# A change to a kernel

A Trainium2 kernel in Tile for eight cores. Each change is traced through the code before it is run; then its result is given, and at the end why.

## The inputs

From the reference program:

~~~python
kernel_name = 'mk_adj_resnorm_d4_adj_r2_e7fe7d'
~~~

The reference program's inputs, by name, type and shape, before any split over the cores:

~~~text
x: bfloat16 [2048, 256]
adj: bfloat16 [2048, 2048]
L0_gnn_W_sa: bfloat16 [256, 256]
L0_gnn_a_sa: bfloat16 [1, 512]
L0_gnn_W_gcnb: bfloat16 [256, 256]
L0_gnn_b_gcnb: bfloat16 [256]
L0_gnn_Wa: bfloat16 [1, 512]
L0_gnn_ba: bfloat16 [1]
L0_gnn_Wb: bfloat16 [1, 512]
L0_gnn_bb: bfloat16 [1]
L1_gnn_W: bfloat16 [8, 256, 32]
L1_gnn_b: bfloat16 [8, 32]
L2_gnn_W: bfloat16 [256, 256]
L2_gnn_b: bfloat16 [256]
L3_gnn_W: bfloat16 [256, 256]
L3_gnn_b: bfloat16 [256]
~~~

## The kernel

This version passes the check below. Parts that the changes do not touch are left out, as marked.

~~~python
from concourse import bass, mybir
from concourse.masks import make_identity
BF = mybir.dt.bfloat16
F32 = mybir.dt.float32
ALU = mybir.AluOpType
ACT = mybir.ActivationFunctionType
ENG = mybir.EngineType
C8 = ("core_a", "core_b", "hbm")
EPS = 1e-5
CC = 0.01 / 0.99
def input_shard_spec():
    return {"x": (C8, None), "adj": (C8, None)}
def kernel(tc, ins, outs):
    nc = tc.nc
    ins = {k: v[:] for k, v in ins.items()}
    out = outs[0]
    groups = [list(range(8))]
    with tc.sbuf_pool(name="sb", bufs=1) as sb, tc.psum_pool(name="ps", bufs=1) as ps:
        def S(shape, dt, name, **kw):
            return sb.tile(shape, dt, name=name, **kw)
        xg0 = [S([128, 8, 256], BF, f"xg0_{t}") for t in range(2)]
        srg = S([128, 8, 4], F32, "srg")
        hg = [S([128, 8, 256], BF, f"hg{t}") for t in range(2)]
        xg = [[S([128, 8, 256], BF, f"xg_{l}_{t}") for t in range(2)] for l in range(4)]
        sg = [[S([128, 8, 1], F32, f"sg_{l}_{t}") for t in range(2)] for l in range(3)]
        shared = [a[:] for p in sg for a in p] + [a[:] for a in xg0] + [a[:] for a in hg] + [srg[:]] + [a[:] for p in xg for a in p]
        ones = S([128, 128], BF, "ones")
        nc.vector.memset(ones[:], 1.0)
        nc.scalar.preload_act_table_set("exp_and_others")
        epst = S([128, 1], F32, "epst")
        nc.vector.memset(epst[:], EPS)
        eps4 = S([128, 1], F32, "eps4")
        nc.vector.memset(eps4[:], 4 * EPS)
        four = S([128, 1], BF, "four")
        nc.vector.memset(four[:], 4.0)
        mhalf = S([128, 1], F32, "mhalf")
        nc.vector.memset(mhalf[:], -0.5)
        x_own = S([128, 2, 256], BF, "x_own")
        nc.sync.dma_start(out=x_own[:], in_=ins["x"].rearrange("(t p) d -> p t d", p=128))
        wsa = S([128, 2, 256], BF, "wsa")
        nc.sync.dma_start(out=wsa[:], in_=ins["L0_gnn_W_sa"].rearrange("(h p) e -> p h e", p=128))
        a_row = S([1, 512], BF, "a_row")
        nc.scalar.dma_start(out=a_row[:], in_=ins["L0_gnn_a_sa"])
        wrow = S([8, 128], BF, "wrow")
        adjn = [S([128, 2, 512], BF, f"adjn{g}") for g in range(4)]
        adj_v = ins["adj"].rearrange("(t p) m -> p t m", p=128)
        def adj_ld(eng, g):
            eng.dma_start(out=adjn[g][:], in_=adj_v[:, :, g * 512 : (g + 1) * 512])
        adj_ld(nc.sync, 0)
        adj_ld(nc.sync, 1)
        adj_ld(nc.sync, 2)
        bab = S([128, 2], BF, "bab")
        nc.sync.dma_start(out=bab[:, 0:1], in_=ins["L0_gnn_ba"].partition_broadcast(128))
        nc.sync.dma_start(out=bab[:, 1:2], in_=ins["L0_gnn_bb"].partition_broadcast(128))
        nc.sync.dma_start(out=wrow[0:4, :], in_=ins["L0_gnn_Wa"].rearrange("o (k p) -> (o k) p", p=128))
        nc.sync.dma_start(out=wrow[4:8, :], in_=ins["L0_gnn_Wb"].rearrange("o (k p) -> (o k) p", p=128))
        babf = S([128, 2], F32, "babf")
        wg = S([128, 2, 258], BF, "wg")
        bg = S([128, 256], BF, "bg")
        w1 = S([128, 2, 256], BF, "w1")
        w2n = S([128, 2, 256], BF, "w2n")
        w3n = S([128, 2, 256], BF, "w3n")
        b1 = S([128, 256], BF, "b1")
        b2 = S([128, 256], BF, "b2")
        b3 = S([128, 256], BF, "b3")
        ident = S([128, 128], BF, "ident")
        make_identity(nc, ident[:])
        onesd = S([128, 128], BF, "onesd")
        nc.gpsimd.memset(onesd[:], -1.0 / 256)
        EN = {ENG.PE, ENG.DVE, ENG.Activation, ENG.Pool, ENG.SP}
        with tc.collective(replica_groups=groups, shared_outs=shared, sems=19) as cc, tc.manual_schedule(engines=EN):
            sems = list(cc.sems)
            def bcast(i, dst, src, pat):
                inc = cc.remote_dma_broadcast_einops(dst, src, remote_sem=sems[i], repeat=pat)
                cc.wait_inc(sems[i], inc, acquire=[dst])
            dmy = ps.tile([128, 512], F32, name="dmy", tag="dmy", bufs=1)
            def warm(n, dst=dmy):
                for _ in range(n):
                    nc.tensor.matmul(dst[:], lhsT=ones[:, 0:128], rhs=ones[:, 0:1].to_broadcast([128, 512]), start=True, stop=True, skip_group_check=True)
            def PT(shape, dt, name, tag, bufs):
                return ps.tile(shape, dt, name=name, tag=tag, bufs=bufs)
            aT = S([128, 16, 256], BF, "aT")
            tps = []
            def adj_t(g):
                tp = PT([128, 4, 256], BF, "tp", "tp", 2)
                tps.append(tp)
                for j in range(4):
                    for t in range(2):
                        nc.tensor.transpose(tp[:, j, t * 128 : (t + 1) * 128], adjn[g][:, t, j * 128 : (j + 1) * 128], ident[:])
            def adj_c(eng, g):
                (nc.scalar.copy if eng else nc.vector.tensor_copy)(aT[:, g * 4 : g * 4 + 4, :], tps[g][:])
            warm(5)
            a_ps = PT([128, 512], F32, "a_ps", "y", 2)
            nc.tensor.matmul(a_ps[:], lhsT=ones[0:1, 0:128], rhs=a_row[:], start=True, stop=True)
            xT_ps = PT([128, 2, 256], BF, "xT_ps", "acc1", 1)
            for t in range(2):
                for h in range(2):
                    nc.tensor.transpose(xT_ps[:, h, t * 128 : (t + 1) * 128], x_own[:, t, h * 128 : (h + 1) * 128], ident[:])
            xT = S([128, 2, 256], BF, "xT")
            nc.scalar.copy(xT[:], xT_ps[:])
            bcast(1, xg0[0][:], x_own[:, 0, :], "R p d -> S p R d")
            vf = S([128, 2, 2], F32, "vf")
            junk = S([128, 256], F32, "junk")
            vc = S([128, 2, 1], BF, "vc")
            vl = S([128, 2, 128], BF, "vl")
            def vec(s):
                for h in range(2):
                    nc.vector.scalar_tensor_tensor(
                        out=junk[:], in0=wsa[:, h, :], scalar=1.0, in1=a_ps[:, (1 - s) * 256 : (2 - s) * 256],
                        op0=ALU.mult, op1=ALU.mult, accum_out=vf[:, h, s : s + 1],
                    )
            vec(0)
            nc.vector.tensor_copy(vc[:], vf[:, :, 0:1])
            warm(1)
            adj_t(0)
            sr_ps = PT([128, 2], F32, "sr_ps", "y", 2)
            k = 0
            for t in range(2):
                for h in range(2):
                    nc.tensor.matmul(sr_ps[:, t : t + 1], lhsT=xT[:, h, t * 128 : (t + 1) * 128], rhs=vc[:, h, :], start=(k == 0), stop=(k == 3), skip_group_check=True)
                    k += 1
            sr = S([128, 2, 2], F32, "sr")
            nc.scalar.activation(sr[:, 1, :], sr_ps[:], ACT.Exp, scale=-0.01)
            nc.scalar.activation(sr[:, 0, :], sr_ps[:], ACT.Copy, scale=-1.0)
            adj_ld(nc.scalar, 3)
            bcast(0, srg[:], sr[:].rearrange("p a t -> p (a t)"), "R p f -> S p R f")
            bcast(2, xg0[1][:], x_own[:, 1, :], "R p d -> S p R d")
            nc.gpsimd.memset(wg[0:1, 0, 0:1], 0.0)
            nc.sync.dma_start(out=wg[:, :, 0:256], in_=ins["L0_gnn_W_gcnb"].rearrange("(h p) e -> p h e", p=128))
            nc.sync.dma_start(out=bg[:], in_=ins["L0_gnn_b_gcnb"].partition_broadcast(128))
            for h in range(2):
                nc.sync.dma_start(out=w1[:, h].rearrange("p (h e) -> p h e", h=8), in_=ins["L1_gnn_W"].rearrange("h (k p) e -> k p h e", p=128)[h])
            nc.sync.dma_start(out=b1[:], in_=ins["L1_gnn_b"].rearrange("h e -> (h e)").partition_broadcast(128))
            for h in range(2):
                nc.sync.dma_start(out=w2n[:, h], in_=ins["L2_gnn_W"].rearrange("(h p) e -> p h e", p=128)[:, h])
            for h in range(2):
                nc.sync.dma_start(out=w3n[:, h], in_=ins["L3_gnn_W"].rearrange("(h p) e -> p h e", p=128)[:, h])
            nc.sync.dma_start(out=b2[:], in_=ins["L2_gnn_b"].partition_broadcast(128))
            nc.sync.dma_start(out=b3[:], in_=ins["L3_gnn_b"].partition_broadcast(128))
            vec(1)
            adj_c(0, 0)
            for h in range(2):
                nc.vector.tensor_scalar(vl[:, h, :], ones[:, 0:128], vf[:, h, 1:2], None, op0=ALU.mult)
            adj_t(1)
            adj_c(1, 1)
            h_ps = PT([128, 2, 256], F32, "h_ps", "dmy", 1)
            for t in range(2):
                for h in range(2):
                    nc.tensor.matmul(h_ps[:, t, :], lhsT=xT[:, h, t * 128 : (t + 1) * 128], rhs=wsa[:, h, :], start=(t == 0 and h == 0), stop=(t == 1 and h == 1), skip_group_check=True)
            h_own = S([128, 2, 256], BF, "h_own")
            for t in range(2):
                (nc.scalar.copy if t else nc.vector.tensor_copy)(h_own[:, t, :], h_ps[:, t, :])
                bcast(17 + t, hg[t][:], h_own[:, t, :], "R p d -> S p R d")
            x2 = S([128, 2, 256], BF, "x2")
            for t in range(2):
                nc.gpsimd.tensor_scalar(x2[:, t, :], x_own[:, t, :], 2.0, None, op0=ALU.mult)
            sl_ps = PT([128, 256], F32, "sl_ps", "sl", 1)
            for h in range(2):
                nc.tensor.matmul(sl_ps[:], lhsT=vl[:, h, :], rhs=xT[:, h, :], start=(h == 0), stop=(h == 1))
            accA = [PT([128, 264], F32, f"accA{t}", f"acc{t}", 1) for t in range(2)]
            lhs0 = lambda kk: xg0[kk // 8][:, kk % 8, :]
            def mm(acc, lhs, rhsT, t, ks, first, last):
                for i, (kk, c) in enumerate(ks):
                    for h in range(2):
                        nc.tensor.matmul(
                            acc[:, h * 128 : (h + 1) * 128], lhsT=lhs(kk)[:, h * 128 : (h + 1) * 128], rhs=rhsT[:, c, t * 128 : (t + 1) * 128],
                            start=(first and i == 0 and h == 0), stop=(last and i == len(ks) - 1 and h == 1), skip_group_check=True,
                        )
            KS = [[(t2 * 8 + r, r * 2 + t2) for r in range(8)] for t2 in range(2)]
            for t in range(2):
                mm(accA[t], lhs0, aT, t, KS[0][:2], True, False)
            for t in range(2):
                mm(accA[t], lhs0, aT, t, KS[0][2:4], False, False)
            adj_t(2)
            for t in range(2):
                mm(accA[t], lhs0, aT, t, KS[1][:4], False, False)
            def degrees(a, b):
                for kk in range(a, b):
                    for t in range(2):
                        nc.tensor.matmul(
                            dg_ps[:, t : t + 1], lhsT=aT[:, kk, t * 128 : (t + 1) * 128], rhs=ones[:, 0:1],
                            start=(t == 0 and kk == 0), stop=(t == 1 and kk == 15), skip_group_check=True,
                        )
            vx = S([128, 2, 3], BF, "vx")
            tab = S([128, 2, 2], F32, "tab")
            epn = S([128, 2], F32, "epn")
            eT = S([128, 16, 256], BF, "eT")
            qm = S([128, 16, 256], BF, "qm")
            ex = S([128, 16, 256], BF, "ex")
            def e_exp(a, b):
                for kk in range(a, b):
                    nc.scalar.activation(ex[:, kk, :], sl_ps[:], ACT.Exp, scale=-0.99, bias=srg[:, kk // 2, kk % 2 : kk % 2 + 1])
            def e_qm(a, b):
                for kk in range(a, b):
                    nc.vector.tensor_scalar(qm[:, kk, :], aT[:, kk, :], 0.0, srg[:, kk // 2, 2 + kk % 2 : 3 + kk % 2], op0=ALU.not_equal, op1=ALU.mult)
            def e_min(g, eng=nc.vector, a=None, b=None):
                a, b = (a, b) if b else (g * 4, g * 4 + 4)
                eng.tensor_tensor(eT[:, a:b, :], ex[:, a:b, :], qm[:, a:b, :], op=ALU.min)
            e_exp(0, 14)
            e_qm(0, 5)
            adj_c(0, 2)
            e_qm(5, 8)
            e_min(0)
            e_qm(8, 10)
            mm(accA[0], lhs0, aT, 0, KS[0][4:6] + KS[1][4:6], False, False)
            adj_t(3)
            wr_ps = PT([128, 8], BF, "wr_ps", "y", 2)
            nc.tensor.transpose(wr_ps[:], wrow[:], ident[0:8, 0:8])
            mm(accA[1], lhs0, aT, 1, KS[0][4:6] + KS[1][4:6], False, False)
            accE = [PT([128, 264], F32, f"accE{t}", "tp", 2) for t in range(2)]
            KN = [(t2 * 8 + r, r * 2 + t2) for r in range(8) for t2 in range(2)]
            def mme(t, ks, first=False):
                for i, (kk, c) in enumerate(ks):
                    nc.tensor.matmul(
                        accE[t][:, 0:256], lhsT=eT[:, c, t * 128 : (t + 1) * 128], rhs=hg[kk // 8][:, kk % 8, :],
                        start=(first and i == 0), stop=False, skip_group_check=True,
                    )
            adj_c(0, 3)
            e_qm(10, 12)
            wrs = S([128, 8], BF, "wrs")
            nc.vector.tensor_copy(wrs[:], wr_ps[:])
            wv = wrs[:].rearrange("p (w k) -> p k w", w=2)
            for h in range(2):
                nc.gpsimd.tensor_copy(vx[:, h, 0:2], wv[:, 2 + h])
                nc.gpsimd.tensor_copy(wg[:, h, 256:258], wv[:, h])
            nc.gpsimd.tensor_copy(vx[:, :, 2:3], vf[:, :, 1:2])
            nc.gpsimd.tensor_copy(babf[:], bab[:])
            e_min(1)
            e_qm(12, 16)
            mme(0, [KN[0], KN[2]], True)
            for t in range(2):
                mm(accA[t], lhs0, aT, t, KS[0][6:] + KS[1][6:], False, True)
            def evac(eng, acc, name):
                s = S([128, 256], BF, name, tag="accs", bufs=4)
                if eng == 0:
                    nc.vector.tensor_copy(s[:], acc[:, 0:256])
                else:
                    nc.scalar.copy(s[:], acc[:, 0:256])
                return s
            sm_ps = PT([128, 2, 3], F32, "sm_ps", "y", 2)
            k = 0
            for t in range(2):
                for h in range(2):
                    nc.tensor.matmul(sm_ps[:, t, :], lhsT=xT[:, h, t * 128 : (t + 1) * 128], rhs=vx[:, h, :], start=(k == 0), stop=(k == 3), skip_group_check=True)
                    k += 1
            sA = [None, None]
            for t in range(2):
                sA[t] = evac(1, accA[t], f"sA{t}")
                e_exp(14 + t, 15 + t)
                if t == 0:
                    nc.scalar.activation(epn[:], sm_ps[:, :, 2], ACT.Exp, scale=0.01)
            nc.vector.tensor_tensor(tab[:], sm_ps[:, :, 0:2], babf[:].unsqueeze(1).to_broadcast([128, 2, 2]), op=ALU.add)
            e_min(2)
            deg = S([128, 2], F32, "deg")
            wmn = S([128, 2], F32, "wmn")
            bst = S([128, 6], F32, "bst")
            bmv = S([128, 2], F32, "bmv")
            epd = S([128, 2], F32, "epd")
            nc.gpsimd.tensor_scalar(epn[:], epn[:], 4 * EPS, None, op0=ALU.mult)
            tb = S([128, 2, 256], BF, "tb")
            att = S([128, 2, 2], F32, "att")
            cst = S([128, 2, 2], F32, "cst")
            rc0 = S([128, 2], F32, "rc0")
            rcb = S([128, 2], F32, "rcb")
            yb = [None, None]
            def post_a(t):
                yb[t] = PT([128, 258], F32, f"yb{t}", "y", 2)
                for h in range(2):
                    nc.tensor.matmul(yb[t][:], lhsT=sA[t][:, h * 128 : (h + 1) * 128], rhs=wg[:, h, :], start=(h == 0), stop=(t == 1 and h == 1), skip_group_check=True)
                if t == 0:
                    nc.tensor.matmul(yb[t][:, 0:256], lhsT=ident[:], rhs=bg[:], start=False, stop=True, skip_group_check=True)
            def gate_in(t):
                nc.vector.tensor_tensor(cst[:, t, :], yb[t][:, 256:258], tab[:, t, :], op=ALU.add)
                nc.scalar.activation(att[:, t, :], cst[:, t, :], ACT.Tanh, scale=0.5)
            def gate_c(t):
                nc.vector.tensor_scalar(cst[:, t, :], att[:, t, :], 1.0, 1e-9, op0=ALU.add, op1=ALU.max)
            def gate(t):
                if t:
                    gate_c(t)
                nc.vector.reciprocal(rc0[:, t : t + 1], cst[:, t, 0:1])
                if t == 0:
                    gate_in(1)
                nc.vector.scalar_tensor_tensor(out=rcb[:, t : t + 1], in0=rc0[:, t : t + 1], scalar=0.25, in1=cst[:, t, 1:2], op0=ALU.mult, op1=ALU.mult)
            dn_ps = [PT([128, 1], F32, f"dn_ps{t}", ("sl", "dmy")[t], 1) for t in range(2)]
            dinv = S([128, 2], F32, "dinv")
            ca = S([128, 2], F32, "ca")
            sc = S([128, 2], F32, "sc")
            ybb = S([128, 256], F32, "ybb")
            def den(t, a, b):
                for kk, c in KN[a:b]:
                    nc.tensor.matmul(dn_ps[t][:], lhsT=eT[:, c, t * 128 : (t + 1) * 128], rhs=four[:], start=(c == 0), stop=(c == 15), skip_group_check=True)
            def gate_den(t):
                if t == 1:
                    nc.vector.tensor_tensor(ybb[:], yb[1][:, 0:256], bg[:], op=ALU.add)
                nc.vector.tensor_scalar(sc[:, t : t + 1], dn_ps[t][:], epn[:, t : t + 1], rcb[:, t : t + 1], op0=ALU.add, op1=ALU.mult)
                tbs(t)
            def gate_inv(t, step):
                if step == 0:
                    nc.vector.tensor_scalar(dinv[:, t : t + 1], dn_ps[t][:], epn[:, t : t + 1], rc0[:, t : t + 1], op0=ALU.add, op1=ALU.mult)
                else:
                    nc.vector.reciprocal(ca[:, t : t + 1], dinv[:, t : t + 1])
            def tbs(t):
                nc.scalar.activation(tb[:, t, :], ybb[:] if t else yb[t][:, 0:256], ACT.Copy, scale=sc[:, t : t + 1])
            wn = [w2n, w3n]
            wnc = [S([128, 2, 256], BF, f"wnc{i}") for i in range(2)]
            wst = S([128, 4, 6], F32, "wst")
            wmv = S([128, 4, 2], F32, "wmv")
            def w_mean(step, i, h):
                j = 2 * i + h
                if step == 0:
                    nc.vector.bn_stats(wst[:, j, :], wn[i][:, h, :])
                elif step == 1:
                    nc.vector.bn_aggr(wmv[:, j, :], wst[:, j, :])
                else:
                    (nc.vector if i else nc.gpsimd).tensor_scalar(wnc[i][:, h, :], wn[i][:, h, :], wmv[:, j, 0:1], None, op0=ALU.subtract)
            mme(0, [KN[1], KN[3], KN[4]])
            post_a(0)
            gate_in(0)
            e_min(3, nc.vector, 12, 14)
            gate_c(0)
            e_min(3, nc.vector, 14, 16)
            mme(0, KN[5:8])
            post_a(1)
            gate(0)
            den(0, 0, 12)
            mme(0, KN[8:11])
            den(0, 12, 16)
            gate_den(0)
            gate_inv(0, 0)
            gate_inv(0, 1)
            gate(1)
            mme(0, KN[11:])
            den(1, 0, 12)
            th = [S([128, 256], BF, f"th{t}") for t in range(2)]
            u0 = [S([128, 256], BF, f"u0_{t}") for t in range(2)]
            def send(l, t, u):
                bcast(3 + 2 * l + t, xg[l][t][:], u[:], "R p d -> S p R d")
            def send_s(l, t, sc):
                bcast(11 + 2 * l + t, sg[l][t][:], sc[:], "R p f -> S p R f")
            w1c = S([128, 2, 256], BF, "w1c")
            wT = [S([128, 2, 256], BF, f"wT{i}") for i in range(2)]
            wp = PT([128, 2, 2, 256], BF, "wp", "sl", 1)
            def w_t(i):
                for oh in range(2):
                    for ih in range(2):
                        nc.tensor.transpose(wp[:, i, ih, oh * 128 : (oh + 1) * 128], wnc[i][:, oh, ih * 128 : (ih + 1) * 128], ident[:])
            degd = S([128, 2], F32, "degd")
            idd = S([128, 2], F32, "idd")
            eid = S([128, 2], F32, "eid")
            sqd = S([128, 2], F32, "sqd")
            def post_e(t):
                nc.tensor.matmul(accE[t][:, 0:256], lhsT=ident[:], rhs=tb[:, t, :], start=False, stop=True, skip_group_check=True)
                nc.scalar.activation(th[t][:], accE[t][:, 0:256], ACT.Tanh, scale=ca[:, t : t + 1])
            def ln0(t):
                nc.vector.tensor_tensor(u0[t][:], th[t][:], x2[:, t, :], op=ALU.add)
                send(0, t, u0[t])
            mv = [[S([128, 2], F32, f"mv{l}_{t}") for t in range(2)] for l in range(4)]
            rs = [[S([128, 1], F32, f"rs{l}_{t}") for t in range(2)] for l in range(4)]
            aS = [S([128, 8, 256], BF, f"aS{t}") for t in range(2)]
            def sc_pool(l, t, r, n):
                hs = slice(n * 128, (n + 1) * 128)
                nc.gpsimd.tensor_scalar(aS[t][:, r, hs], aT[:, 2 * r + t, hs], sg[l - 1][t][:, r, :], None, op0=ALU.mult)
            def sc1(l, t, r):
                if l != 2 and (t, r) == (1, 6):
                    for n in range(2 if l == 3 else 1):
                        sc_pool(l, t, r, n)
                elif r % 4 == 3:
                    nc.scalar.activation(aS[t][:, r, :], aT[:, 2 * r + t, :], ACT.Copy, scale=sg[l - 1][t][:, r, :])
                else:
                    nc.vector.tensor_scalar(aS[t][:, r, :], aT[:, 2 * r + t, :], sg[l - 1][t][:, r, :], None, op0=ALU.mult)
            def scale_a(l, t, ra, rb):
                for r in range(ra, rb):
                    if l == 2 or (t, r) != (0, 6) and (l, t, r) != (3, 0, 3):
                        sc1(l, t, r)
            def stats(l, t, src):
                st = S([128, 6], F32, f"st{l}_{t}")
                if l == 0 and t == 1:
                    for r in range(2):
                        sc1(1, 0, r)
                    for n in range(2):
                        sc_pool(1, 0, 6, n)
                if l == 2 and t == 1:
                    sc1(3, 0, 0)
                    sc1(3, 0, 1)
                nc.vector.bn_stats(st[:], src)
                if (l, t) == (0, 0):
                    gate_inv(1, 0)
                if l == 2 and t == 1:
                    sc1(3, 0, 2)
                if l < 2 and t == 1:
                    sc1(l + 1, 0, 0 if l else 2)
                nc.vector.bn_aggr(mv[l][t][:], st[:])
                if (l, t) == (0, 0):
                    gate_inv(1, 1)
            def rstd0(t):
                if t == 0:
                    vv = S([128, 1], F32, f"vv{t}")
                    nc.vector.tensor_scalar(vv[:], mv[0][t][:, 1:2], 4 * EPS, None, op0=ALU.add)
                    nc.gpsimd.tensor_tensor(rs[0][t][:], vv[:], mhalf[:], op=ALU.pow)
                else:
                    nc.scalar.activation(rs[0][t][:], mv[0][t][:, 1:2], ACT.Abs_reciprocal_sqrt, bias=eps4[:])
                send_s(0, t, rs[0][t])
            mme(1, KN[:1], True)
            post_e(0)
            den(1, 12, 16)
            gate_den(1)
            ln0(0)
            stats(0, 0, u0[0][:])
            rstd0(0)
            mme(1, KN[1:])
            post_e(1)
            w_mean(0, 0, 0)
            w_mean(1, 0, 0)
            w_mean(2, 0, 0)
            w_mean(0, 0, 1)
            w_mean(1, 0, 1)
# ... lines 417 to 420 left out
            w_mean(2, 0, 1)
            dg_ps = PT([128, 2], F32, "dg_ps", "dmy", 1)
            degrees(0, 8)
            w1m = PT([128, 256], F32, "w1m", "tp", 2)
            for h in range(2):
                nc.tensor.matmul(w1m[:], lhsT=onesd[:], rhs=w1[:, h, :], start=(h == 0), stop=(h == 1))
            degrees(8, 16)
            bb = [[b1, b1], [S([128, 256], F32, f"bb2_{t}") for t in range(2)], [S([128, 256], F32, f"bb3_{t}") for t in range(2)]]
            def neg_mean(eng, t):
                eng.tensor_scalar(nmr[t][:], mv[2][t][:, 0:1], rsl[t][:], -1.0, op0=ALU.mult, op1=ALU.mult)
            nmr = [S([128, 1], F32, f"nmr{t}") for t in range(2)]
            def resid(l, t, u, sc, split=False):
                tmp = S([128, 256], F32, f"tmp{l}_{t}")
                if l == 3:
                    nc.scalar.activation(tmp[:], u, ACT.Identity, scale=sc[:], bias=nmr[t][:])
                else:
                    nc.vector.tensor_scalar(tmp[:], u, mv[l - 1][t][:, 0:1], sc[:], op0=ALU.subtract, op1=ALU.mult)
                return tmp if split else resid_b(l, t, tmp)
            def resid2(t, u, sc):
                rr = S([128, 256], BF, f"r2_{t}")
                nc.vector.scalar_tensor_tensor(out=rr[:], in0=u, scalar=sc[:], in1=bb[1][t][:], op0=ALU.mult, op1=ALU.add)
                return rr
            def resid_b(l, t, tmp):
                rr = S([128, 256], BF, f"r{l}_{t}")
                nc.gpsimd.tensor_tensor(rr[:], tmp[:], bb[l - 1][t][:], op=ALU.add)
                return rr
            uu, rsl = u0, rs[0]
            for l in range(1, 4):
                cur = xg[l - 1]
                yprev = y if l > 1 else None
                acc = [PT([128, 264], F32, f"acc{l}_{t}", f"acc{t}", 1) for t in range(2)]
                y = [PT([128, 256], F32, f"yy{l}_{t}", "y", 2) for t in range(2)] if l < 3 else [a[:, 0:256] for a in acc]
                def mml(n, t, rs_, first, last):
                    for i, r in enumerate(rs_):
                        if l == 3:
                            nc.tensor.matmul(
                                y[n], lhsT=aS[t][:, r, n * 128 : (n + 1) * 128], rhs=cur[t][:, r, :],
                                start=(first and i == 0), stop=(last and i == len(rs_) - 1), skip_group_check=True,
                            )
                            continue
                        for h in range(2):
                            nc.tensor.matmul(
                                acc[n][:, h * 128 : (h + 1) * 128], lhsT=cur[t][:, r, h * 128 : (h + 1) * 128], rhs=aS[t][:, r, n * 128 : (n + 1) * 128],
                                start=(first and i == 0 and h == 0), stop=(last and i == len(rs_) - 1 and h == 1), skip_group_check=True,
                            )
                RO = [0, 1, 2, 4, 6, 5, 3, 7] if l == 1 else [0, 1, 2, 4, 5, 6, 3, 7] if l == 2 else [0, 1, 2, 3, 4, 5, 6, 7]
                NB = 7
                rr = [None, None]
                scale_a(l, 0, (3, 1, 3)[l - 1], 8)
                src = [v[:] for v in uu] if l < 3 else [v[:] for v in yprev]
                if l == 1:
                    rr[0] = resid(l, 0, src[0], rsl[0], split=True)
                    nc.vector.tensor_scalar(degd[:], dg_ps[:], 1e-8, None, op0=ALU.add)
                    nc.vector.tensor_copy(deg[:], dg_ps[:])
# ... lines 475 to 509 left out
                def ident_r(t):
                    nc.tensor.matmul(y[t][:], lhsT=ident[:], rhs=rr[t][:], start=(l < 3), stop=False, skip_group_check=True)
# ... lines 512 to 522 left out
                def wmm(t, s):
                    if t == 0 and l == 2:
                        ident_r(t)
                    for h in range(2):
                        rhs = w1c[:, h, :] if l == 1 else wT[l - 2][:, h, :]
                        nc.tensor.matmul(y[t][:], lhsT=s[:, h * 128 : (h + 1) * 128], rhs=rhs, start=False, stop=(h == 1), skip_group_check=True)
                def rT_in(t):
                    for h in range(2):
                        nc.tensor.transpose(rT_ps[t][:, h], (rr if l == 2 else [rr2])[t][:, h * 128 : (h + 1) * 128], ident[:])
                    if t:
                        nc.scalar.copy(rT[t][:], rT_ps[t])
                def v_r(t):
                    for h in range(2):
                        nc.tensor.matmul(vp[t][:], lhsT=rT[t][:, h, :], rhs=wT[1][:, h, :], start=(h == 0), stop=False, skip_group_check=True)
                def v_s(t, s):
                    for h in range(2):
                        nc.tensor.matmul(vp[t][:], lhsT=s[:, h * 128 : (h + 1) * 128], rhs=w23[:, h, :], start=False, stop=(h == 1), skip_group_check=True)
# ... lines 540 to 547 left out
                def ev(t):
                    nc.scalar.copy(un[t][:], y[t][:] if l == 1 else vp[t][:])
                    send(l, t, un[t])
                def rstd(t):
                    nc.scalar.activation(
                        rs[l][t][:], mv[l][t][:, 1:2], ACT.Abs_reciprocal_sqrt,
                        scale=degd[:, t : t + 1] if l == 2 else 1.0, bias=epst[:] if l == 1 else epd[:, t : t + 1],
                    )
                    if l < 3:
                        send_s(l, t, rs[l][t])
                def rstd_q(t):
                    nc.scalar.activation(rq[t][:], mv[2][t][:, 1:2], ACT.Abs_reciprocal_sqrt, scale=idd[:, t : t + 1], bias=eid[:, t : t + 1])
                def fin(t):
                    nc.scalar.activation(un[t][:], y[t][:], ACT.Copy, scale=rs[l][t][:])
                    send(l, t, un[t])
# ... lines 563 to 663 left out
~~~

## The check

Each version is built for the chip and then run in the instruction-level simulator with its race detector on. The run must end, and the outputs must be finite and agree with the reference within bounds. A version can fail by a data race, a semaphore race, a deadlock, NaN or inf, wrong values, a read of memory that it has not written, or a refusal by the build. The simulator fills memory that was never written with NaN and refuses most reads of bytes that still belong to an earlier tile. Tile gives a tile its slot at its first write; tiles of one tag take their slots in the order in which the code first writes them, while other ready work may be reordered; a deadlock over slots is found when the kernel is built.

## Change 1, to the kernel above

~~~diff
--- before.py
+++ after.py
@@ -18,12 +18,12 @@
     with tc.sbuf_pool(name="sb", bufs=1) as sb, tc.psum_pool(name="ps", bufs=1) as ps:
         def S(shape, dt, name, **kw):
             return sb.tile(shape, dt, name=name, **kw)
-        xg0 = [S([128, 8, 256], BF, f"xg0_{t}") for t in range(2)]
+        gg = [S([128, 8, 258], BF, f"gg{t}") for t in range(2)]
         srg = S([128, 8, 4], F32, "srg")
         hg = [S([128, 8, 256], BF, f"hg{t}") for t in range(2)]
         xg = [[S([128, 8, 256], BF, f"xg_{l}_{t}") for t in range(2)] for l in range(4)]
         sg = [[S([128, 8, 1], F32, f"sg_{l}_{t}") for t in range(2)] for l in range(3)]
-        shared = [a[:] for p in sg for a in p] + [a[:] for a in xg0] + [a[:] for a in hg] + [srg[:]] + [a[:] for p in xg for a in p]
+        shared = [a[:] for p in sg for a in p] + [a[:] for a in gg] + [a[:] for a in hg] + [srg[:]] + [a[:] for p in xg for a in p]
         ones = S([128, 128], BF, "ones")
         nc.vector.memset(ones[:], 1.0)
         nc.scalar.preload_act_table_set("exp_and_others")
@@ -41,21 +41,19 @@
         nc.sync.dma_start(out=wsa[:], in_=ins["L0_gnn_W_sa"].rearrange("(h p) e -> p h e", p=128))
         a_row = S([1, 512], BF, "a_row")
         nc.scalar.dma_start(out=a_row[:], in_=ins["L0_gnn_a_sa"])
+        wg = S([128, 2, 258], BF, "wg")
+        nc.scalar.dma_start(out=wg[:, :, 0:256], in_=ins["L0_gnn_W_gcnb"].rearrange("(h p) e -> p h e", p=128))
         wrow = S([8, 128], BF, "wrow")
+        nc.scalar.dma_start(out=wrow[0:4, :], in_=ins["L0_gnn_Wa"].rearrange("o (k p) -> (o k) p", p=128))
+        nc.scalar.dma_start(out=wrow[4:8, :], in_=ins["L0_gnn_Wb"].rearrange("o (k p) -> (o k) p", p=128))
         adjn = [S([128, 2, 512], BF, f"adjn{g}") for g in range(4)]
         adj_v = ins["adj"].rearrange("(t p) m -> p t m", p=128)
-        def adj_ld(eng, g):
-            eng.dma_start(out=adjn[g][:], in_=adj_v[:, :, g * 512 : (g + 1) * 512])
-        adj_ld(nc.sync, 0)
-        adj_ld(nc.sync, 1)
-        adj_ld(nc.sync, 2)
+        for g in range(4):
+            nc.sync.dma_start(out=adjn[g][:], in_=adj_v[:, :, g * 512 : (g + 1) * 512])
         bab = S([128, 2], BF, "bab")
         nc.sync.dma_start(out=bab[:, 0:1], in_=ins["L0_gnn_ba"].partition_broadcast(128))
         nc.sync.dma_start(out=bab[:, 1:2], in_=ins["L0_gnn_bb"].partition_broadcast(128))
-        nc.sync.dma_start(out=wrow[0:4, :], in_=ins["L0_gnn_Wa"].rearrange("o (k p) -> (o k) p", p=128))
-        nc.sync.dma_start(out=wrow[4:8, :], in_=ins["L0_gnn_Wb"].rearrange("o (k p) -> (o k) p", p=128))
         babf = S([128, 2], F32, "babf")
-        wg = S([128, 2, 258], BF, "wg")
         bg = S([128, 256], BF, "bg")
         w1 = S([128, 2, 256], BF, "w1")
         w2n = S([128, 2, 256], BF, "w2n")
@@ -98,11 +96,15 @@
                     nc.tensor.transpose(xT_ps[:, h, t * 128 : (t + 1) * 128], x_own[:, t, h * 128 : (h + 1) * 128], ident[:])
             xT = S([128, 2, 256], BF, "xT")
             nc.scalar.copy(xT[:], xT_ps[:])
-            bcast(1, xg0[0][:], x_own[:, 0, :], "R p d -> S p R d")
+            wr_ps = PT([128, 8], BF, "wr_ps", "acc0", 1)
+            nc.tensor.transpose(wr_ps[:], wrow[:], ident[0:8, 0:8])
             vf = S([128, 2, 2], F32, "vf")
             junk = S([128, 256], F32, "junk")
             vc = S([128, 2, 1], BF, "vc")
             vl = S([128, 2, 128], BF, "vl")
+            vx = S([128, 2, 3], BF, "vx")
+            tab = S([128, 2, 2], F32, "tab")
+            epn = S([128, 2], F32, "epn")
             def vec(s):
                 for h in range(2):
                     nc.vector.scalar_tensor_tensor(
@@ -110,9 +112,11 @@
                         op0=ALU.mult, op1=ALU.mult, accum_out=vf[:, h, s : s + 1],
                     )
             vec(0)
+            wv = wr_ps[:].rearrange("p (w k) -> p k w", w=2)
+            nc.vector.tensor_copy(wg[:, :, 256:258], wv[:, 0:2])
             nc.vector.tensor_copy(vc[:], vf[:, :, 0:1])
+            nc.vector.tensor_copy(vx[:, :, 0:2], wv[:, 2:4])
             warm(1)
-            adj_t(0)
             sr_ps = PT([128, 2], F32, "sr_ps", "y", 2)
             k = 0
             for t in range(2):
@@ -122,11 +126,16 @@
             sr = S([128, 2, 2], F32, "sr")
             nc.scalar.activation(sr[:, 1, :], sr_ps[:], ACT.Exp, scale=-0.01)
             nc.scalar.activation(sr[:, 0, :], sr_ps[:], ACT.Copy, scale=-1.0)
-            adj_ld(nc.scalar, 3)
             bcast(0, srg[:], sr[:].rearrange("p a t -> p (a t)"), "R p f -> S p R f")
-            bcast(2, xg0[1][:], x_own[:, 1, :], "R p d -> S p R d")
-            nc.gpsimd.memset(wg[0:1, 0, 0:1], 0.0)
-            nc.sync.dma_start(out=wg[:, :, 0:256], in_=ins["L0_gnn_W_gcnb"].rearrange("(h p) e -> p h e", p=128))
+            g_ps = [PT([128, 258], F32, f"g_ps{t}", ("acc1", "sl")[t], 1) for t in range(2)]
+            g_own = S([128, 2, 258], BF, "g_own")
+            for t in range(2):
+                for h in range(2):
+                    nc.tensor.matmul(g_ps[t][:], lhsT=xT[:, h, t * 128 : (t + 1) * 128], rhs=wg[:, h, :], start=(h == 0), stop=(h == 1))
+            for t in range(2):
+                nc.scalar.copy(g_own[:, t, :], g_ps[t][:])
+                bcast(1 + t, gg[t][:], g_own[:, t, :], "R p d -> S p R d")
+            nc.gpsimd.memset(bg[0:1, 0:1], 0.0)
             nc.sync.dma_start(out=bg[:], in_=ins["L0_gnn_b_gcnb"].partition_broadcast(128))
             for h in range(2):
                 nc.sync.dma_start(out=w1[:, h].rearrange("p (h e) -> p h e", h=8), in_=ins["L1_gnn_W"].rearrange("h (k p) e -> k p h e", p=128)[h])
@@ -137,10 +146,12 @@
                 nc.sync.dma_start(out=w3n[:, h], in_=ins["L3_gnn_W"].rearrange("(h p) e -> p h e", p=128)[:, h])
             nc.sync.dma_start(out=b2[:], in_=ins["L2_gnn_b"].partition_broadcast(128))
             nc.sync.dma_start(out=b3[:], in_=ins["L3_gnn_b"].partition_broadcast(128))
+            adj_t(0)
             vec(1)
+            for h in range(2):
+                nc.scalar.activation(vl[:, h, :], ones[:, 0:128], ACT.Copy, scale=vf[:, h, 1:2])
+            nc.gpsimd.tensor_copy(vx[:, :, 2:3], vf[:, :, 1:2])
             adj_c(0, 0)
-            for h in range(2):
-                nc.vector.tensor_scalar(vl[:, h, :], ones[:, 0:128], vf[:, h, 1:2], None, op0=ALU.mult)
             adj_t(1)
             adj_c(1, 1)
             h_ps = PT([128, 2, 256], F32, "h_ps", "dmy", 1)
@@ -157,23 +168,29 @@
             sl_ps = PT([128, 256], F32, "sl_ps", "sl", 1)
             for h in range(2):
                 nc.tensor.matmul(sl_ps[:], lhsT=vl[:, h, :], rhs=xT[:, h, :], start=(h == 0), stop=(h == 1))
-            accA = [PT([128, 264], F32, f"accA{t}", f"acc{t}", 1) for t in range(2)]
-            lhs0 = lambda kk: xg0[kk // 8][:, kk % 8, :]
-            def mm(acc, lhs, rhsT, t, ks, first, last):
-                for i, (kk, c) in enumerate(ks):
-                    for h in range(2):
+            adj_t(2)
+            sm_ps = PT([128, 2, 3], F32, "sm_ps", "y", 2)
+            k = 0
+            for t in range(2):
+                for h in range(2):
+                    nc.tensor.matmul(sm_ps[:, t, :], lhsT=xT[:, h, t * 128 : (t + 1) * 128], rhs=vx[:, h, :], start=(k == 0), stop=(k == 3), skip_group_check=True)
+                    k += 1
+            nc.gpsimd.tensor_copy(babf[:], bab[:])
+            adj_t(3)
+            yb = [PT([128, 264], F32, f"yb{t}", f"acc{t}", 1) for t in range(2)]
+            def mma(ks, first=False, last=False):
+                for t in range(2):
+                    for i, (kk, c) in enumerate(ks):
                         nc.tensor.matmul(
-                            acc[:, h * 128 : (h + 1) * 128], lhsT=lhs(kk)[:, h * 128 : (h + 1) * 128], rhs=rhsT[:, c, t * 128 : (t + 1) * 128],
-                            start=(first and i == 0 and h == 0), stop=(last and i == len(ks) - 1 and h == 1), skip_group_check=True,
+                            yb[t][:, 0:258], lhsT=aT[:, c, t * 128 : (t + 1) * 128], rhs=gg[kk // 8][:, kk % 8, :],
+                            start=(first and i == 0), stop=(last and t == 1 and i == len(ks) - 1), skip_group_check=True,
                         )
+                    if last and t == 0:
+                        nc.tensor.matmul(yb[t][:, 0:256], lhsT=ident[:], rhs=bg[:], start=False, stop=True, skip_group_check=True)
             KS = [[(t2 * 8 + r, r * 2 + t2) for r in range(8)] for t2 in range(2)]
-            for t in range(2):
-                mm(accA[t], lhs0, aT, t, KS[0][:2], True, False)
-            for t in range(2):
-                mm(accA[t], lhs0, aT, t, KS[0][2:4], False, False)
-            adj_t(2)
-            for t in range(2):
-                mm(accA[t], lhs0, aT, t, KS[1][:4], False, False)
+            mma(KS[0][:4], True)
+            mma(KS[0][4:6])
+            mma(KS[1][:6])
             def degrees(a, b):
                 for kk in range(a, b):
                     for t in range(2):
@@ -181,9 +198,6 @@
                             dg_ps[:, t : t + 1], lhsT=aT[:, kk, t * 128 : (t + 1) * 128], rhs=ones[:, 0:1],
                             start=(t == 0 and kk == 0), stop=(t == 1 and kk == 15), skip_group_check=True,
                         )
-            vx = S([128, 2, 3], BF, "vx")
-            tab = S([128, 2, 2], F32, "tab")
-            epn = S([128, 2], F32, "epn")
             eT = S([128, 16, 256], BF, "eT")
             qm = S([128, 16, 256], BF, "qm")
             ex = S([128, 16, 256], BF, "ex")
@@ -196,17 +210,17 @@
             def e_min(g, eng=nc.vector, a=None, b=None):
                 a, b = (a, b) if b else (g * 4, g * 4 + 4)
                 eng.tensor_tensor(eT[:, a:b, :], ex[:, a:b, :], qm[:, a:b, :], op=ALU.min)
+            nc.scalar.activation(epn[:], sm_ps[:, :, 2], ACT.Exp, scale=0.01)
+            nc.gpsimd.tensor_scalar(epn[:], epn[:], 4 * EPS, None, op0=ALU.mult)
             e_exp(0, 14)
-            e_qm(0, 5)
+            e_qm(0, 4)
             adj_c(0, 2)
-            e_qm(5, 8)
+            nc.vector.tensor_tensor(tab[:], sm_ps[:, :, 0:2], babf[:].unsqueeze(1).to_broadcast([128, 2, 2]), op=ALU.add)
+            e_qm(4, 8)
+            adj_c(0, 3)
             e_min(0)
-            e_qm(8, 10)
-            mm(accA[0], lhs0, aT, 0, KS[0][4:6] + KS[1][4:6], False, False)
-            adj_t(3)
-            wr_ps = PT([128, 8], BF, "wr_ps", "y", 2)
-            nc.tensor.transpose(wr_ps[:], wrow[:], ident[0:8, 0:8])
-            mm(accA[1], lhs0, aT, 1, KS[0][4:6] + KS[1][4:6], False, False)
+            e_qm(8, 12)
+            e_min(1)
             accE = [PT([128, 264], F32, f"accE{t}", "tp", 2) for t in range(2)]
             KN = [(t2 * 8 + r, r * 2 + t2) for r in range(8) for t2 in range(2)]
             def mme(t, ks, first=False):
@@ -215,21 +229,6 @@
                         accE[t][:, 0:256], lhsT=eT[:, c, t * 128 : (t + 1) * 128], rhs=hg[kk // 8][:, kk % 8, :],
                         start=(first and i == 0), stop=False, skip_group_check=True,
                     )
-            adj_c(0, 3)
-            e_qm(10, 12)
-            wrs = S([128, 8], BF, "wrs")
-            nc.vector.tensor_copy(wrs[:], wr_ps[:])
-            wv = wrs[:].rearrange("p (w k) -> p k w", w=2)
-            for h in range(2):
-                nc.gpsimd.tensor_copy(vx[:, h, 0:2], wv[:, 2 + h])
-                nc.gpsimd.tensor_copy(wg[:, h, 256:258], wv[:, h])
-            nc.gpsimd.tensor_copy(vx[:, :, 2:3], vf[:, :, 1:2])
-            nc.gpsimd.tensor_copy(babf[:], bab[:])
-            e_min(1)
-            e_qm(12, 16)
-            mme(0, [KN[0], KN[2]], True)
-            for t in range(2):
-                mm(accA[t], lhs0, aT, t, KS[0][6:] + KS[1][6:], False, True)
             def evac(eng, acc, name):
                 s = S([128, 256], BF, name, tag="accs", bufs=4)
                 if eng == 0:
@@ -237,50 +236,27 @@
                 else:
                     nc.scalar.copy(s[:], acc[:, 0:256])
                 return s
-            sm_ps = PT([128, 2, 3], F32, "sm_ps", "y", 2)
-            k = 0
-            for t in range(2):
-                for h in range(2):
-                    nc.tensor.matmul(sm_ps[:, t, :], lhsT=xT[:, h, t * 128 : (t + 1) * 128], rhs=vx[:, h, :], start=(k == 0), stop=(k == 3), skip_group_check=True)
-                    k += 1
-            sA = [None, None]
-            for t in range(2):
-                sA[t] = evac(1, accA[t], f"sA{t}")
-                e_exp(14 + t, 15 + t)
-                if t == 0:
-                    nc.scalar.activation(epn[:], sm_ps[:, :, 2], ACT.Exp, scale=0.01)
-            nc.vector.tensor_tensor(tab[:], sm_ps[:, :, 0:2], babf[:].unsqueeze(1).to_broadcast([128, 2, 2]), op=ALU.add)
-            e_min(2)
+            mma(KS[0][6:] + KS[1][6:], last=True)
             deg = S([128, 2], F32, "deg")
             wmn = S([128, 2], F32, "wmn")
             bst = S([128, 6], F32, "bst")
             bmv = S([128, 2], F32, "bmv")
             epd = S([128, 2], F32, "epd")
-            nc.gpsimd.tensor_scalar(epn[:], epn[:], 4 * EPS, None, op0=ALU.mult)
             tb = S([128, 2, 256], BF, "tb")
             att = S([128, 2, 2], F32, "att")
             cst = S([128, 2, 2], F32, "cst")
             rc0 = S([128, 2], F32, "rc0")
             rcb = S([128, 2], F32, "rcb")
-            yb = [None, None]
-            def post_a(t):
-                yb[t] = PT([128, 258], F32, f"yb{t}", "y", 2)
-                for h in range(2):
-                    nc.tensor.matmul(yb[t][:], lhsT=sA[t][:, h * 128 : (h + 1) * 128], rhs=wg[:, h, :], start=(h == 0), stop=(t == 1 and h == 1), skip_group_check=True)
-                if t == 0:
-                    nc.tensor.matmul(yb[t][:, 0:256], lhsT=ident[:], rhs=bg[:], start=False, stop=True, skip_group_check=True)
             def gate_in(t):
                 nc.vector.tensor_tensor(cst[:, t, :], yb[t][:, 256:258], tab[:, t, :], op=ALU.add)
                 nc.scalar.activation(att[:, t, :], cst[:, t, :], ACT.Tanh, scale=0.5)
             def gate_c(t):
                 nc.vector.tensor_scalar(cst[:, t, :], att[:, t, :], 1.0, 1e-9, op0=ALU.add, op1=ALU.max)
-            def gate(t):
-                if t:
-                    gate_c(t)
-                nc.vector.reciprocal(rc0[:, t : t + 1], cst[:, t, 0:1])
-                if t == 0:
-                    gate_in(1)
-                nc.vector.scalar_tensor_tensor(out=rcb[:, t : t + 1], in0=rc0[:, t : t + 1], scalar=0.25, in1=cst[:, t, 1:2], op0=ALU.mult, op1=ALU.mult)
+            def gate(t, step):
+                if step == 0:
+                    nc.vector.reciprocal(rc0[:, t : t + 1], cst[:, t, 0:1])
+                else:
+                    nc.vector.scalar_tensor_tensor(out=rcb[:, t : t + 1], in0=rc0[:, t : t + 1], scalar=0.25, in1=cst[:, t, 1:2], op0=ALU.mult, op1=ALU.mult)
             dn_ps = [PT([128, 1], F32, f"dn_ps{t}", ("sl", "dmy")[t], 1) for t in range(2)]
             dinv = S([128, 2], F32, "dinv")
             ca = S([128, 2], F32, "ca")
@@ -313,24 +289,32 @@
                     nc.vector.bn_aggr(wmv[:, j, :], wst[:, j, :])
                 else:
                     (nc.vector if i else nc.gpsimd).tensor_scalar(wnc[i][:, h, :], wn[i][:, h, :], wmv[:, j, 0:1], None, op0=ALU.subtract)
-            mme(0, [KN[1], KN[3], KN[4]])
-            post_a(0)
-            gate_in(0)
-            e_min(3, nc.vector, 12, 14)
-            gate_c(0)
-            e_min(3, nc.vector, 14, 16)
-            mme(0, KN[5:8])
-            post_a(1)
-            gate(0)
-            den(0, 0, 12)
-            mme(0, KN[8:11])
-            den(0, 12, 16)
+            for t in range(2):
+                gate_in(t)
+            e_exp(14, 16)
+            e_qm(12, 14)
+            for t in range(2):
+                gate_c(t)
+            e_qm(14, 15)
+            for t in range(2):
+                gate(t, 0)
+            e_qm(15, 16)
+            for t in range(2):
+                gate(t, 1)
+            e_min(2)
+            e_min(3)
+            mme(0, KN[0:8:2], True)
+            mme(0, KN[1:8:2])
+            mme(1, KN[:4], True)
+            den(0, 0, 8)
+            mme(1, KN[4:6])
+            mme(0, KN[8:12])
+            den(0, 8, 16)
             gate_den(0)
             gate_inv(0, 0)
             gate_inv(0, 1)
-            gate(1)
-            mme(0, KN[11:])
-            den(1, 0, 12)
+            mme(0, KN[12:])
+            den(1, 0, 16)
             th = [S([128, 256], BF, f"th{t}") for t in range(2)]
             u0 = [S([128, 256], BF, f"u0_{t}") for t in range(2)]
             def send(l, t, u):
@@ -400,14 +384,13 @@
                 else:
                     nc.scalar.activation(rs[0][t][:], mv[0][t][:, 1:2], ACT.Abs_reciprocal_sqrt, bias=eps4[:])
                 send_s(0, t, rs[0][t])
-            mme(1, KN[:1], True)
+            mme(1, KN[6:7])
             post_e(0)
-            den(1, 12, 16)
             gate_den(1)
             ln0(0)
             stats(0, 0, u0[0][:])
             rstd0(0)
-            mme(1, KN[1:])
+            mme(1, KN[7:])
             post_e(1)
             w_mean(0, 0, 0)
             w_mean(1, 0, 0)
~~~

### Trace

1. Hunks in order.
 - `xg0` becomes `gg`, [128, 8, 258] BF, also in `shared`.
 - The `wg` and `wrow` loads move to the scalar queue, and all four `adjn` loads go on sync.
 - `wr_ps` moves from tag "y" to "acc0", and `wg`/`vx` are filled by DVE straight from it.
 - The x broadcasts go; new `g_ps` (tags "acc1", "sl") and `g_own` feed sems 1 and 2.
 - The delay memset moves from `wg` to `bg`.
 - `adj_t(0)` moves later, and `vl` moves to ACT.
 - `sm_ps` moves earlier; `yb` goes to "acc0"/"acc1"; `mma` replaces `mm`/`accA`/`post_a`.
 - The e-chain, gate, `mme` and `den` sequences are reordered.

2. Algebra. Old: the accumulated x sum, rounded in `sA`, times `wg`. New: `g_own` = x·`wg`, broadcast, then `mma` gives `lhsT=aT[:, c, ...]`, `rhs=gg[kk // 8][:, kk % 8, :]`. A matmul is lhsT.T @ rhs, so rows are own nodes and the columns are 256 features plus 2 gates. By associativity the value is the same; only the place of the bf16 rounding moves. For `KS[0]` entry r, kk = r and c = 2r; for `KS[1]`, kk = 8+r and c = 2r+1. `gg[t2]` slot r thus holds core r's half t2, matching aT chunk 2r+t2.

3. `mma` coverage. The calls take KS[0][:4] (c 0,2,4,6), KS[0][4:6] (8,10), KS[1][:6] (1..11 odd), then KS[0][6:] (12,14) and KS[1][6:] (13,15). That is all 16 once. Start is set only on the first call at i=0, and the two t lie in different banks. 258 fp32 is 1032 B, within a 2 KiB bank. `bg` enters yb[0] by the ident matmul and yb[1] through `ybb`, as `gate_den(1)` expects. Is a stop missing on yb[0] columns 256:258? The old `post_a(0)` had the same flag shape, and the Trainium skill on PSUM says the last flag has no hardware effect and a synchronised mid-group read is allowed. No value changes.

4. `wg` and `vx` writers. `wg[:, :, 0:256]` comes from the DMA and `wg[:, :, 256:258]` from `wv[:, 0:2]`, shape [128, 2, 2] as (k, w). Old code copied `wv[:, h]` for h=0,1: equal. `vx[:, :, 0:2]` takes `wv[:, 2:4]`, as `wv[:, 2 + h]` did, and `vx[:, :, 2:3]` comes from `vf` after `vec(1)`. The PSUM read is on VectorE, which may read bf16 there; the gpsimd copies touch only SBUF. `wrow` is filled by two scalar DMAs before the transpose. Every byte has a writer.

5. Tag "acc1": `xT_ps`, `g_ps0`, `yb1`, then the layer accs. `xT_ps` is read by `nc.scalar.copy(xT[:], xT_ps[:])`, written before `g_ps`. `g_ps0` is read by the `g_own` copy, before `mma`. `yb1` is last read by `ybb` and `gate_in(1)`, both before layer 1. Tag "acc0": `wr_ps` has its two DVE readers before `mma`; `yb0` is last read by `tbs(0)`. Each reader precedes the next tile's first write.

6. Tag "sl": `g_ps1`, `sl_ps`, `dn_ps0`, `wp`. `sl_ps` waits for the second `g_own` copy on ACT, which needs only the g matmuls. `dn_ps0` waits for the last reader of `sl_ps`, now `e_exp(14, 16)`, which stands behind two Tanh on ACT. Could that be a cycle? Tanh needs the `gate_in` add, which needs `mma(..., last=True)`; on PE that stands before every `mme` and `den`. No cycle.

7. Tag "y": `a_ps`, `sr_ps`, `sm_ps`, then layer tiles. `sm_ps` needs a slot of the tag free; the last reader of `a_ps` is `vec(1)` on DVE, which waits on nothing later than `a_ps` and `wr_ps` transposes, already earlier on PE. `sm_ps` also needs the gpsimd `vx` copy, which for its data needs only `vec(1)`. Removing `yb` from "y" leaves fewer claims. Tag "dmy": `dmy`, `h_ps`, `dn_ps1`, `dg_ps`; the last `dn_ps1` read, `gate_inv(1, 0)`, sits in `stats(0, 0, ...)`, before `degrees`.

8. Tag "tp", two slots. `adj_t(2)` waits for `adj_c(0, 0)`, and `adj_t(3)` waits for `adj_c(1, 1)` on ACT; both are written earlier. `adj_c(1, 1)` stands behind the `vl` activations, which for their data need `vec(1)`. `accE0` and `accE1` wait for `adj_c(0, 2)` and `adj_c(0, 3)`, both written before the first `mme`. accE0's first write precedes accE1's. `mma(KS[0][4:6])` on PE waits for `adj_c(0, 2)`, which sits behind `e_qm(0, 4)` and hence `srg`. Every core sends `srg` from `sr`, before any of this, so PE cannot be waiting on itself through a peer.

9. DVE order: `e_qm(0,4)`, `adj_c(0,2)`, `tab`, `e_qm(4,8)`, `adj_c(0,3)`, `e_min(0)`, `e_qm(8,12)`, `e_min(1)`, the gates with `e_qm` 12 to 16 between, `e_min(2)`, `e_min(3)`. `tab` needs `sm_ps`, before `adj_t(3)` on PE. Both minima need `ex` 0..7 from `e_exp(0, 14)`, ahead of Tanh on ACT. `gate_in` needs PE's final `mma`, whose aT group 3 has already been copied on DVE. `qm` spans 0..15 and `ex` spans 0..15, so `eT` is fully written.

10. `mme` and `den`. KN[i] has c=i. For t=0: evens 0..6, odds 1..7, 8..11, 12..15. For t=1: 0..3, 4..5, 6, 7..15. Each chunk appears once, with start on c=0. `den(0)`: 0..7, 8..15; `den(1)`: 0..15, so its start at c=0 and stop at c=15 are met before `gate_den(1)`. The removed `den(1, 12, 16)` lies inside that range.

11. Gates. `gate_c` for both t precedes `gate(t, 0)` (`rc0`), which precedes `gate(t, 1)` (`rcb`), and all precede `gate_den(0)`. `epn` gets Exp on ACT and is then multiplied on gpsimd; both are written before its first reader. `babf` is written before `tab`.

12. Broadcasts. Sems 1 and 2 are still used once each; dst [128, 8, 258] matches `g_own[:, t, :]` of [128, 258]. Does another send already use 1 or 2? The printed ones use 0, 3 to 16 and 17/18; none does. The internals of `remote_dma_broadcast_einops` are not shown.

13. Delay memset and `bg`: `nc.gpsimd.memset(bg[0:1, 0:1], 0.0)` precedes the overwriting DMA on the same tile, a tracked overlap; `mma` reads `bg` after it. `vl` by ACT Copy with a per-partition fp32 scale has the form of the `sc1` scaling. SBUF growth is 64 B for `gg` plus about 1 KiB for `g_own`, against removed `wrs`.

14. Lines 417 to 420 and the later omitted parts cannot be traced; the printed uses of `yb`, `KN` and `evac` all resolve, and no printed line still names `xg0`, `lhs0` or `accA`.

15. Weighing. No fault follows from the printed lines. The riskiest new access is PE reading `gg` and aT in `mma` while `dn_ps0` waits behind Tanh; the placement of `mma(KS[0][6:] + KS[1][6:], last=True)` before all `mme`/`den` closes it. The remaining doubt is tolerance and unseen code. The forecast is that the version should pass.

Verdict before the run: it passes the check (chance of passing: 86 in 100).

### Result

The version read memory that it had not written, or went out of bounds.

~~~text
concourse.bass_interp.WorkerFailure: Worker process crashed during simulation: 2 (exit code 1), 3 (exit code 1), 4 (exit code 1), 5 (exit code 1), 6 (exit code 1), 7 (exit code 1), 8 (exit code 1)
Worker 2 raised RuntimeError: Attempt to read data for sbuf tensor aT_173 (id: 50) accessed memory that's uninitialized
(The other workers' errors are in this exception's `raised`, and on stderr.)
~~~

## Trying a fix

Worker 2's line says that `aT` was read where nothing had been written; it gives no chunk. `adj_c(g)` fills chunks 4g to 4g+3. When the change's early `mma` calls are written, only `adj_c(0, 0)` and `adj_c(1, 1)` stand above them, so chunks 0 to 7 exist. `mma(KS[0][4:6])` reads chunks 8 and 10, and `mma(KS[1][:6])` reads 1 to 11 odd, so also 9 and 11. `adj_c(0, 2)` is written further down, so Tile sees a read before a write and makes PE wait for nothing; step 8 assumed that wait. The old code read these chunks after `adj_c(0, 2)`. A repair must put those four reads below it. Moving only them leaves chunks 0 to 7 early and the DVE order unchanged. The last `mma` already follows `adj_c(0, 3)`.

~~~diff
--- before.py
+++ after.py
@@ -190,6 +190,5 @@
             KS = [[(t2 * 8 + r, r * 2 + t2) for r in range(8)] for t2 in range(2)]
             mma(KS[0][:4], True)
-            mma(KS[0][4:6])
-            mma(KS[1][:6])
+            mma(KS[1][:4])
             def degrees(a, b):
                 for kk in range(a, b):
@@ -216,4 +215,5 @@
             e_qm(0, 4)
             adj_c(0, 2)
+            mma(KS[0][4:6] + KS[1][4:6])
             nc.vector.tensor_tensor(tab[:], sm_ps[:, :, 0:2], babf[:].unsqueeze(1).to_broadcast([128, 2, 2]), op=ALU.add)
             e_qm(4, 8)
~~~

Chunks 8 to 11 are now read after their copy, so Tile adds the wait. The three `mma` groups take 8, 4 and 4 chunks, 16 in all, with one start per bank. `adj_t(2)` and `adj_t(3)` stay ahead on PE, and the copy needs only `adj_t(2)`, so no cycle arises. No tile is added. What remains is a fault that the early stop hid: the broadcasts of 258 columns, tolerance, or a left-out line. Chance of passing: 87 in 100.

The patched version passed the check.

The run confirms that placing the reads of chunks 8 to 11 below `adj_c(0, 2)` clears the fault and that no second one stood behind it; the patched version was not run on a chip. It cures, giving up only the early place of chunks 8 to 11. Moving `adj_c(0, 2)` above the `mma` calls would also put the write before the reads; that was not run. "the copy needs only `adj_t(2)`" is false: on DVE it stands behind `e_qm(0, 4)`, which needs `srg`.

## Why change 1 failed

A read is ordered only behind writes that the code places before it; a write placed later waits for the read instead. Here `adj_c(0, 2)` is written below the `mma` calls that read chunks 8 to 11, and the message names `aT`. Before the change, the early `mm` calls stayed within copied chunks.

On a chip (not run) the matmuls would accumulate whatever bytes SBUF held into `yb`, so the harm is real.

The trace in hindsight. Step 8 went wrong: "`mma(KS[0][4:6])` on PE waits for `adj_c(0, 2)`, which sits behind `e_qm(0, 4)`". It took a need for data as a wait on its writer, without checking which line comes first. In the failing version the dependency ran the other way, with the copy waiting for the matmuls.

Step 3 listed the right chunks but checked only that each appears once, never against the copies written so far. Step 15 then offered the placement of the last `mma` as the line that closes the risk; of the chunks of `aT`, that line bears only on 12 to 15.

Step 15's "No fault follows from the printed lines" is false for the same reason: the printed order of the `mma` calls and `adj_c(0, 2)` shows the fault.

To carry over. When matmuls over a tile filled in groups are moved ahead of some of the copies, list the chunk indices each call reads and check that every copy filling them stands above it in the code.
